# A change to a kernel

A Trainium2 kernel in Tile for eight cores. Each change is traced through the code before it is run; then its result is given, and at the end why.

## The inputs

From the reference program:

~~~python
kernel_name = 'mk_sandwich_d1_jaxref_r4_d23767'
_drawn_inputs = setup_float32
def setup_float32(seed: int=0):
    np.random.seed(seed)
    _w = jnp.asarray
    def _L0_attn_setup():
        import jax, jax.numpy as jnp
        import numpy as np
        def log_g(x):
            return jnp.where(x >= 0, jnp.log(jax.nn.relu(x) + 0.5), -jax.nn.softplus(-x))
        key = jax.random.key(0)
        k1, k2, k3 = jax.random.split(key, 3)
        B, S, D = (4, 1024, 512)
        D_INNER = int(D * 1.5)
        x = jax.random.normal(k1, (B, S, D), dtype=jnp.float32)
        w_hg = jax.random.normal(k2, (D, 2 * D_INNER), dtype=jnp.float32) * D ** (-0.5)
        w_out = jax.random.normal(k3, (D_INNER, D), dtype=jnp.float32) * D_INNER ** (-0.5)
        return {'x': x, 'w_hg': w_hg, 'w_out': w_out}
    _L0_attn_in = _L0_attn_setup()
    def _L0_ffn_setup():
        import jax, jax.numpy as jnp
        import numpy as np
        NUM_EXPERTS = 8
        TOP_K = 2
        EMB = 512
        MLP = 1024
        B, S = (4, 256)
        key = jax.random.key(0)
        ks = jax.random.split(key, 5)
        scale_x = 1.0
        return {'x': jax.random.normal(ks[0], (B, S, EMB), dtype=jnp.float32), 'gate_kernel': jax.random.normal(ks[1], (EMB, NUM_EXPERTS), dtype=jnp.float32) / np.sqrt(EMB), 'w0_kernel': jax.random.normal(ks[2], (NUM_EXPERTS, EMB, MLP), dtype=jnp.float32) / np.sqrt(EMB), 'w1_kernel': jax.random.normal(ks[3], (NUM_EXPERTS, EMB, MLP), dtype=jnp.float32) / np.sqrt(EMB), 'wo_kernel': jax.random.normal(ks[4], (NUM_EXPERTS, MLP, EMB), dtype=jnp.float32) / np.sqrt(MLP)}
    _L0_ffn_in = _L0_ffn_setup()
    _d = {'L0_attn_x': _L0_attn_in['x'], 'L0_attn_w_hg': _L0_attn_in['w_hg'], 'L0_attn_w_out': _L0_attn_in['w_out'], 'L0_ffn_gate_kernel': _L0_ffn_in['gate_kernel'], 'L0_ffn_w0_kernel': _L0_ffn_in['w0_kernel'], 'L0_ffn_w1_kernel': _L0_ffn_in['w1_kernel'], 'L0_ffn_wo_kernel': _L0_ffn_in['wo_kernel']}
    _x0 = _d['L0_attn_x']
    _d['L0_attn_x'] = jax.random.normal(jax.random.fold_in(jax.random.key(0), 1), (2, 1024, 512), dtype=_x0.dtype)
    del _x0
    return _d
def setup_float32(seed=0):
    import zlib
    import numpy as np
    out = dict(_drawn_inputs(seed))
    spreads = {}
    factors = {}
    for name, (base, spread) in spreads.items():
        noise = np.random.default_rng([zlib.crc32(name.encode()), seed]).standard_normal(out[name].shape)
        drawn = base * np.exp(spread * noise) if base else spread * noise
        out[name] = jnp.asarray(drawn.astype(out[name].dtype))
    for name, factor in factors.items():
        out[name] = (out[name] * factor).astype(out[name].dtype)
    return out
def setup_inputs():
    return {k: jnp.asarray(v).astype(jnp.bfloat16) for k, v in setup_float32(0).items()}
~~~

## The kernel

This version passes the check below.

~~~python
import numpy as np
from concourse import dve_ops, mybir
import concourse.bass as bass
from concourse.libnrt import PhysicalAddress, get_dma_mask_from_physical, logical_to_physical_core_id
BF = mybir.dt.bfloat16
F16 = mybir.dt.float16
F32 = mybir.dt.float32
I32 = mybir.dt.int32
U32 = mybir.dt.uint32
ALU = mybir.AluOpType
ACT = mybir.ActivationFunctionType
ET = mybir.EngineType
RG = [list(range(8))]
EPS = 1e-5
DEPTH = 4
NE = 4
W = 512
BIG = 3.38e38
YW = 1024 + W
def input_shard_spec():
    return {
        "L0_attn_x": ("core_a", ("core_b", "hbm"), None),
        "L0_ffn_w0_kernel": ("hbm", None, None),
        "L0_ffn_w1_kernel": ("hbm", None, None),
        "L0_ffn_wo_kernel": ("hbm", None, None),
    }
def kernel(tc, ins, outs):
    nc = tc.nc
    pe = nc.tensor
    x_in = ins["L0_attn_x"]
    whg_in = ins["L0_attn_w_hg"]
    wout_in = ins["L0_attn_w_out"]
    g_in = ins["L0_ffn_gate_kernel"]
    w0_in, w1_in, wo_in = ins["L0_ffn_w0_kernel"], ins["L0_ffn_w1_kernel"], ins["L0_ffn_wo_kernel"]
    out = outs[0]
    ctab = np.zeros((8, 20), np.float32)
    for c in range(8):
        for s in range(8):
            m = 1.0 if (s // 4 == c // 4 and s % 4 < c % 4) else 0.0
            ctab[c, s] = m
            ctab[c, 8 + s] = 1.0 - m
        ctab[c, 16:20] = NE * (c % 2) + np.arange(NE)
    ctab_t = nc.inline_tensor(ctab, name="ctab")
    sb_cm = tc.sbuf_pool(name="sb", bufs=1)
    sb = sb_cm.__enter__()
    at_cm = tc.sbuf_pool(name="at", bufs=1)
    ps_cm = tc.psum_pool(name="ps", bufs=1)
    ps = ps_cm.__enter__()
    at = at_cm.__enter__()
    chain = []
    def load(dst, src):
        d = nc.sync.dma_start(out=dst, in_=src)
        if len(chain) >= DEPTH:
            tc.add_manual_dep(d.ins, chain[-DEPTH].ins.name, mybir.DependencyInfo(mybir.DependencyClass.Sync, mybir.DependencyReason.DATA), reason="pace")
        chain.append(d)
    x_sb = sb.tile([128, 2, 512], BF, name="x_sb")
    nc.sync.dma_start(out=x_sb[:, 0], in_=x_in[0, 0:128])
    nc.scalar.dma_start(out=x_sb[:, 1], in_=x_in[0, 128:256])
    whg = at.tile([128, 4, 1536], BF, name="whg")
    whg_v = whg_in.rearrange("(k p) e -> p k e", p=128)
    for lo in (0, 384):
        nc.sync.dma_start(out=whg[:, :, lo:lo + 384], in_=whg_v[:, :, lo:lo + 384])
        nc.sync.dma_start(out=whg[:, :, 768 + lo:1152 + lo], in_=whg_v[:, :, 768 + lo:1152 + lo])
    wout = at.tile([128, 6, 512], BF, name="wout")
    nc.sync.dma_start(out=wout[:], in_=wout_in.rearrange("(k p) d -> p k d", p=128))
    gk = sb.tile([128, 4, 8], BF, name="gk")
    nc.scalar.dma_start(out=gk[:], in_=g_in.rearrange("(k p) e -> p k e", p=128))
    pid = nc.scalar.partition_id()
    cm = sb.tile([128, 20], F32, name="cm")
    nc.scalar.dma_start(out=cm[:], in_=ctab_t[bass.ds(pid, 1), :].to_broadcast([128, 20]))
    wts, walls = [], []
    for e in range(NE):
        wall = sb.tile([128, 24, 512], BF, name=f"wall_{e}")
        walls.append(wall)
        w0 = wall[:, 0:8].rearrange("p (k a) m -> p k (a m)", a=2)
        w1 = wall[:, 8:16].rearrange("p (k a) m -> p k (a m)", a=2)
        wo = wall[:, 16:24]
        for dst, srcw in ((w0, w0_in[e]), (w1, w1_in[e]), (wo, wo_in[e])):
            n = dst.shape[1]
            sv = srcw.rearrange("(k p) m -> p k m", p=128)
            for q in range(4):
                load(dst[:, q * n // 4:(q + 1) * n // 4], sv[:, q * n // 4:(q + 1) * n // 4])
        wts.append((w0, w1, wo))
    hb = [ps.tile([128, 512], F32, name=f"hb{i}") for i in range(4)]
    yb = [ps.tile([128, 512], F32, name=f"yb{i}") for i in range(2)]
    G = ps.tile([128, 512], F32, name="G")
    H0 = ps.tile([128, 4, 128], F16, name="H0")
    H = [H0[:], yb[1][:].bitcast(F16)[:, 0:512].rearrange("p (a b) -> p a b", a=4)]
    zb = sb.tile([128, 512], BF, name="zb")
    nc.vector.memset(zb[:], 0.0)
    def warm(n, rhs):
        for _ in range(n):
            pe.matmul(hb[3][:, 0:rhs.shape[1]], zb[:, 0:128], rhs, start=True, stop=True, skip_group_check=True)
    pe.matmul(G[:], zb[:, 0:128], zb[:], start=True, stop=True, skip_group_check=True)
    warm(8, zb[:])
    tiny = sb.tile([128, 1], F32, name="tiny")
    nc.vector.memset(tiny[:], 0.0)
    nc.scalar.activation(tiny[:], tiny[:], ACT.Sigmoid)
    nhalf = sb.tile([128, 1], F32, name="nhalf")
    nc.vector.memset(nhalf[:], -0.5)
    zeros = sb.tile([128, 256], F32, name="zeros")
    nc.vector.memset(zeros[:], 0.0)
    onesf = sb.tile([128, 9], F32, name="onesf")
    nc.vector.memset(onesf[:], 1.0)
    ones16 = sb.tile([128, 128], F16, name="ones16")
    nc.gpsimd.memset(ones16[:], 1.0)
    id16 = sb.tile([128, 128], F16, name="id16")
    nc.gpsimd.affine_select(out=id16[:], in_=ones16[:], pattern=[[-1, 128]], compare_op=ALU.is_equal, fill=0.0, base=0, channel_multiplier=1)
    ones = sb.tile([128, 128], BF, name="ones")
    nc.gpsimd.memset(ones[:], 1.0)
    tri = sb.tile([128, 128], BF, name="tri")
    nc.gpsimd.affine_select(out=tri[:], in_=ones[:], pattern=[[1, 128]], compare_op=ALU.is_gt, fill=0.0, base=0, channel_multiplier=-1)
    idb = sb.tile([128, 128], BF, name="idb")
    nc.gpsimd.affine_select(out=idb[:], in_=ones[:], pattern=[[-1, 128]], compare_op=ALU.is_equal, fill=0.0, base=0, channel_multiplier=1)
    def rstd(mv, nm):
        rs = sb.tile([128, 1], F32, name=f"rs_{nm}")
        ve = sb.tile([128, 1], F32, name=f"ve_{nm}")
        nc.vector.tensor_scalar(out=ve[:], in0=mv[:, 1:2], scalar1=EPS, scalar2=None, op0=ALU.add)
        nc.gpsimd.tensor_tensor(out=rs[:], in0=ve[:], in1=nhalf[:], op=ALU.pow)
        return rs
    def stats(srcap, nm):
        st = sb.tile([128, 6], F32, name=f"st_{nm}")
        mv = sb.tile([128, 2], F32, name=f"mv_{nm}")
        nc.vector.bn_stats(st[:], srcap)
        nc.vector.bn_aggr(mv[:], st[:])
        return mv, rstd(mv, nm)
    x1s = sb.tile([128, 2, 512], F32, name="x1s")
    x2n = sb.tile([128, 2, 512], F16, name="x2n")
    xpe = sb.tile([128, 2, 512], F16, name="xpe")
    ypo = sb.tile([128, 2, 512], BF, name="ypo")
    ype = sb.tile([128, 2, 512], BF, name="ype")
    xo = sb.tile([128, 2, 512], BF, name="xo")
    every = walls[0][:, 0:16].rearrange("p (r t) d -> p r t d", t=2)
    recv = sb.tile([96, 128], F16, name="recv")
    shift = sb.tile([128, 2], F32, name="shift")
    posm = sb.tile([128, 4, NE], F32, name="posm")
    w12 = sb.tile([128, 4, 2], F32, name="w12")
    slot = sb.tile([128, 4, 2], F32, name="slot")
    cnt_i = sb.tile([1, 16], I32, name="cnt_i")
    off_i = sb.tile([1, 8], I32, name="off_i")
    yp = sb.tile([128, 4, YW], BF, name="yp")
    mkz = sb.tile([128, 8, NE], BF, name="mkz")
    nc.vector.memset(mkz[:], 0.0)
    sA = sb.tile([128, 6, 9], F32, name="sA")
    sH = sb.tile([128, 6, 9], F32, name="sH")
    nc.vector.memset(sA[:], 0.0)
    nc.vector.memset(sH[:], 0.0)
    def to_pair(cc, dst, srcap, sem):
        for arm in tc.SwitchCoreId([ET.Pool], n=128):
            pa = PhysicalAddress.from_phys(arm.pa.phys ^ 1)
            cc.remote_dma(dst, srcap, remote_sem=sem, pid=pa.pnc, routing_id=pa.rid, dma_engine_mask=0xFFFF)
        cc.wait_inc(sem, 16, acquire=[dst])
    cc_cm = tc.collective(replica_groups=RG, shared_outs=[recv[:], xpe[:]], sems=3)
    cc = cc_cm.__enter__()
    xnT = at.tile([128, 4, 256], F16, name="xnT")
    for t in range(2):
        mv, rs = stats(x_sb[:, t], f"x{t}")
        xn = sb.tile([128, 512], F16, name=f"xn{t}")
        nc.vector.tensor_scalar(out=xn[:], in0=x_sb[:, t], scalar1=mv[:, 0:1], scalar2=rs[:], op0=ALU.subtract, op1=ALU.mult)
        for k in range(4):
            pe.transpose(H[t][:, k], xn[:, k * 128:(k + 1) * 128], id16[:])
        (nc.scalar.copy if t == 0 else nc.vector.tensor_copy)(xnT[:, :, t * 128:(t + 1) * 128], H[t])
    hl = at.tile([128, 6, 256], F16, name="hl")
    Ac = at.tile([128, 6, 256], F16, name="Ac")
    with tc.sbuf_pool(name="sc", bufs=3) as sc:
        for j in range(6):
            hg = hb[j % 3][:].rearrange("p (s c) -> p s c", s=2)
            for s in range(2):
                for k in range(4):
                    pe.matmul(hg[:, s], whg[:, k, s * 768 + j * 128:s * 768 + (j + 1) * 128], xnT[:, k], start=(k == 0), stop=(k == 3), skip_group_check=True)
            a = sc.tile([128, 256], F32, name="a")
            last_a = nc.scalar.activation(a[:], hg[:, 1], ACT.Sigmoid, scale=-1.0)
            sg = sc.tile([128, 2, 256], F32, name="sg")
            g = sc.tile([128, 256], F32, name="g")
            if j in (1, 2, 3):
                rl = sc.tile([128, 256], F32, name="rl")
                ng = sc.tile([128, 256], F32, name="ng")
                nc.scalar.activation(ng[:], hg[:, 0], ACT.Relu, scale=-1.0)
                nc.scalar.activation(rl[:], hg[:, 0], ACT.Relu)
                nc.scalar.activation(sg[:, 1], hg[:, 1], ACT.Sigmoid)
                nc.scalar.activation(sg[:, 0], ng[:], ACT.Sigmoid, scale=-1.0)
                nc.gpsimd.tensor_tensor(out=g[:], in0=rl[:], in1=sg[:, 0], op=ALU.add)
            else:
                nc.scalar.activation(sg[:], hg, ACT.Sigmoid)
                nc.vector.scalar_tensor_tensor(out=g[:], in0=hg[:, 0], scalar=0.5, in1=sg[:, 0], op0=ALU.add, op1=ALU.max)
            v = sc.tile([128, 256], F32, name="v")
            nc.gpsimd.tensor_tensor(out=v[:], in0=g[:], in1=sg[:, 1], op=ALU.mult)
            nc.vector.tensor_tensor_scan(out=Ac[:, j], data0=a[:], data1=zeros[:], initial=1.0, op0=ALU.mult, op1=ALU.add)
            nc.vector.tensor_tensor_scan(out=hl[:, j], data0=a[:], data1=v[:], initial=0.0, op0=ALU.mult, op1=ALU.add)
    ends = sb.tile([128, 12], F16, name="ends")
    nc.vector.tensor_copy(ends[:, 0:6], Ac[:, :, 255])
    nc.vector.tensor_copy(ends[:, 6:12], hl[:, :, 255])
    pe.transpose(H[0][0:12, 0], ends[:], id16[:])
    endsT = sb.tile([12, 128], F16, name="endsT")
    ecp = nc.vector.tensor_copy(endsT[:], H[0][0:12, 0])
    warm(12, hl[:, 5])
    inc = cc.remote_dma_broadcast_einops(recv[:], endsT[:], remote_sem=cc.sems[0], repeat="R p f -> S (R p) f")
    cc.wait_inc(cc.sems[0], inc, acquire=[recv[:]])
    def later(ins_):
        tc.add_manual_dep(ins_.ins, ecp.ins.name, mybir.DependencyInfo(mybir.DependencyClass.Sync, mybir.DependencyReason.DATA), reason="idle time")
    iota1 = sb.tile([128, 512], F16, name="iota1")
    later(nc.gpsimd.iota(iota1[:], pattern=[[1, 512]], base=1, channel_multiplier=0, allow_small_or_imprecise_dtypes=True))
    iota10 = sb.tile([128, 1024], F16, name="iota10")
    later(nc.gpsimd.iota(iota10[:], pattern=[[1, 1024]], base=1, channel_multiplier=0, allow_small_or_imprecise_dtypes=True))
    yz = nc.scalar.copy(yp[:].rearrange("p d (a b) -> p (d a) b", b=512), zb[:].unsqueeze(1).to_broadcast([128, 12, 512]))
    tc.add_manual_dep(yz.ins, last_a.ins.name, mybir.DependencyInfo(mybir.DependencyClass.Sync, mybir.DependencyReason.DATA), reason="idle time")
    for t in range(2):
        for j in range(6):
            pe.matmul(yb[t][:], hl[:, j, t * 128:(t + 1) * 128], wout[:, j], start=(j == 0), stop=False, skip_group_check=True)
    rps = H0[:, 0, 0:96].rearrange("p (a b) -> p a b", a=8)
    pe.transpose(H0[:, 0, 0:96], recv[:], id16[0:96, 0:96])
    for _ in range(6):
        pe.matmul(hb[3][:], recv[:], zb[0:96, :], start=True, stop=True, skip_group_check=True)
    rv = rps.rearrange("p r i -> p i r")
    cm_m = cm[:, 0:8].unsqueeze(1).to_broadcast([128, 6, 8])
    cm_n = cm[:, 8:16].unsqueeze(1).to_broadcast([128, 6, 8])
    nc.vector.tensor_tensor(out=sA[:, :, 1:9], in0=rv[:, 0:6], in1=cm_n, op=ALU.max)
    nc.vector.tensor_tensor(out=sH[:, :, 1:9], in0=rv[:, 6:12], in1=cm_m, op=ALU.mult)
    hin = sb.tile([128, 6, 9], F32, name="hin")
    nc.vector.tensor_tensor_scan(out=hin[:].rearrange("p a b -> p (a b)"), data0=sA[:].rearrange("p a b -> p (a b)"), data1=sH[:].rearrange("p a b -> p (a b)"), initial=0.0, op0=ALU.mult, op1=ALU.add)
    Ah = at.tile([128, 6, 256], F16, name="Ah")
    for j in range(6):
        if True:
            nc.vector.tensor_scalar(out=Ah[:, j], in0=Ac[:, j], scalar1=hin[:, j, 8:9], scalar2=None, op0=ALU.mult)
    for t in range(2):
        for j in range(6):
            pe.matmul(yb[t][:], Ah[:, j, t * 128:(t + 1) * 128], wout[:, j], start=False, stop=(j == 5), skip_group_check=True)
    warm(14, Ah[:, 5])
    x2T = at.tile([128, 4, 4, 128], F16, name="x2T")
    lp = G[:, 0:32].rearrange("p (t e) -> p t e", t=4)
    def logits(t, srcap, eng):
        for k in range(4):
            pe.transpose(H[t % 2][:, k], srcap[:, k * 128:(k + 1) * 128], id16[:])
        eng(x2T[:, t], H[t % 2])
        for k in range(4):
            pe.matmul(lp[:, t], x2T[:, t, k], gk[:, k], start=(k == 0), stop=(k == 3), skip_group_check=True)
    def half(t):
        mv, rs = stats(yb[t][:], f"o{t}")
        nc.vector.scalar_tensor_tensor(out=x1s[:, t], in0=yb[t][:], scalar=rs[:], in1=x_sb[:, t], op0=ALU.mult, op1=ALU.add)
        st = sb.tile([128, 6], F32, name=f"st_y{t}")
        mv2 = sb.tile([128, 2], F32, name=f"mv_y{t}")
        nc.vector.bn_stats(st[:], x1s[:, t])
        nc.vector.bn_aggr(mv2[:], st[:])
        return mv, rs, mv2
    def norm(t, mv2, cs):
        rs2 = rstd(mv2, f"y{t}")
        nc.vector.tensor_scalar(out=x2n[:, t], in0=x1s[:, t], scalar1=mv2[:, 0:1], scalar2=rs2[:], op0=ALU.subtract, op1=ALU.mult)
        to_pair(cc, xpe[:, t], x2n[:, t], cs)
    h0 = half(0)
    rs20 = rstd(h0[2], "y0")
    h1 = half(1)
    nc.vector.tensor_scalar(out=x2n[:, 0], in0=x1s[:, 0], scalar1=h0[2][:, 0:1], scalar2=rs20[:], op0=ALU.subtract, op1=ALU.mult)
    to_pair(cc, xpe[:, 0], x2n[:, 0], cc.sems[1])
    norm(1, h1[2], cc.sems[2])
    for t, hh in ((0, h0), (1, h1)):
        nc.gpsimd.tensor_tensor(out=shift[:, t:t + 1], in0=hh[0][:, 0:1], in1=hh[1][:], op=ALU.mult)
    for t in range(2):
        logits(t, x2n[:, t], nc.scalar.copy)
    logits(2, xpe[:, 0], nc.scalar.copy)
    warm(8, x2n[:, 1, 0:256])
    logits(3, xpe[:, 1], nc.vector.tensor_copy)
    lgb = sb.tile([128, 32], BF, name="lgb")
    nc.scalar.copy(lgb[:], G[:, 0:32])
    for _ in range(5):
        pe.matmul(hb[3][0:32, :], lgb[:], zb[:], start=True, stop=True, skip_group_check=True)
    mx = sb.tile([128, 4, 8], F32, name="mx")
    ix = sb.tile([128, 4, 8], U32, name="ix")
    for t in range(4):
        nc.vector.max(mx[:, t], lp[:, t])
        nc.vector.max_index(ix[:, t], mx[:, t], lp[:, t])
    dd = sb.tile([128, 4], F32, name="dd")
    nc.gpsimd.tensor_tensor(out=dd[:], in0=mx[:, :, 0], in1=mx[:, :, 1], op=ALU.subtract)
    nc.scalar.activation(w12[:, :, 0], dd[:], ACT.Sigmoid)
    nc.scalar.activation(w12[:, :, 1], dd[:], ACT.Sigmoid, scale=-1.0)
    nc.scalar.activation(tiny[:], w12[:, 0, 0:1], ACT.Silu)
    mjj = sb.tile([128, 4, 2, NE], BF, name="mjj")
    nc.vector.tensor_tensor(out=mjj[:], in0=cm[:, 16:20].unsqueeze(1).unsqueeze(1).to_broadcast([128, 4, 2, NE]), in1=ix[:, :, 0:2].unsqueeze(3).to_broadcast([128, 4, 2, NE]), op=ALU.is_equal)
    mk = mkz[:, 4:8]
    nc.vector.tensor_tensor(out=mk, in0=mjj[:, :, 0], in1=mjj[:, :, 1], op=ALU.add)
    rp = G[:, 32:52].rearrange("p (t e) -> p t e", t=5)
    for s_ in range(1, 5):
        pe.matmul(rp, ones[:], mkz[:, 4 - s_:9 - s_], start=(s_ == 1), stop=False, skip_group_check=True)
    pe.matmul(rp[:, 0:4], tri[:], mk, start=False, stop=True, skip_group_check=True)
    for _ in range(4):
        pe.matmul(hb[3][0:32, :], mkz[:].rearrange("p a b -> p (a b)"), zb[:], start=True, stop=True, skip_group_check=True)
    nc.vector.scalar_tensor_tensor(out=posm[:], in0=rp[:, 0:4], scalar=1.0, in1=mk, op0=ALU.add, op1=ALU.mult)
    nc.vector.tensor_scalar(out=cnt_i[:, 0:4], in0=rp[0:1, 4], scalar1=1.0, scalar2=None, op0=ALU.max)
    rsb = sb.tile([128, 5, NE], F32, name="rsb")
    nc.vector.tensor_copy(rsb[:], rp)
    xt = [x2n[:, 0], x2n[:, 1], xpe[:, 0], xpe[:, 1]]
    cc_cm.__exit__(None, None, None)
    at_cm.__exit__(None, None, None)
    ff_cm = tc.sbuf_pool(name="ff", bufs=2)
    ff = ff_cm.__enter__()
    srs = {}
    def shapes(eng, first, cols, top, nm):
        regs = [eng.alloc_register(f"{nm}{i}") for i in range(4)]
        eng.load(regs, cnt_i[0:1, cols:cols + 4])
        for i in range(4):
            c = eng.snap(regs[i], min_val=1, max_val=top)
            sr = eng.shape_register(first + i)
            eng.move_shape([sr], [[(1, c), (1, 1), (1, 1), (1, 1)]])
            srs[eng, first + i] = sr
    def dyn(eng, i, ap):
        return ap.shape_from_register(srs[eng, i])
    shapes(pe, 0, 0, W, "cntp")
    shapes(nc.scalar, 0, 0, W, "cnta")
    gb = [yb[0], yb[1], G]
    lb = hb + [G]
    lbn = [0]
    def onehots(e):
        P = [ff.tile([128, W], BF, name=f"P{t}") for t in range(4)]
        for t in range(4):
            o, i = P[t][:], iota1[:]
            if e > 0:
                o, i = dyn(nc.vector, e, o), dyn(nc.vector, e, i)
            nc.vector.tensor_scalar(out=o, in0=i, scalar1=posm[:, t, e:e + 1], scalar2=None, op0=ALU.is_equal)
        return P
    def gather(e, P, d, xg):
        z = gb[d % 3 if e == 0 else d % 2]
        for t in range(4):
            pe.matmul(dyn(pe, e, z[:]), xt[t][:, d * 128:(d + 1) * 128], dyn(pe, e, P[t][:]), start=(t == 0), stop=(t == 3), skip_group_check=True)
        if e == 0 or d % 2 == 0:
            nc.scalar.activation(dyn(nc.scalar, e, xg[:, d]), dyn(nc.scalar, e, z[:]), ACT.Copy)
        else:
            nc.vector.tensor_copy(dyn(nc.vector, e, xg[:, d]), dyn(nc.vector, e, z[:]))
    muls = []
    def L1(e, xg, fill):
        w0, w1, _ = wts[e]
        hT = ff.tile([128, 8, W], BF, name="hT")
        for m in range(8):
            h = [lb[lbn[0] % 5], lb[(lbn[0] + 1) % 5]]
            lbn[0] += 2
            for s, wt in ((0, w0), (1, w1)):
                for k in range(4):
                    pe.matmul(dyn(pe, e, h[s][:]), wt[:, k, m * 128:(m + 1) * 128], dyn(pe, e, xg[:, k]), start=(k == 0), stop=(k == 3), skip_group_check=True)
            sl_ = ff.tile([128, W], BF, name="sl", bufs=3)
            nc.scalar.activation(dyn(nc.scalar, e, sl_[:]), dyn(nc.scalar, e, h[0][:]), ACT.Silu)
            mul = nc.vector.custom_op(dve_ops.TENSOR_MUL_SAT, out=dyn(nc.vector, e, hT[:, m]), in0=dyn(nc.vector, e, sl_[:]), in1=dyn(nc.vector, e, h[1][:]), s0=BIG, s1=-BIG)
            muls.append(mul)
            for f in fill.get(m, ()):
                f()
        return hT
    def L2(e, hT, d):
        wo = wts[e][2]
        z = yb[d % 2] if e < 3 or d < 2 else hb[d - 2]
        for k in range(8):
            pe.matmul(dyn(pe, e, z[:]), wo[:, k, d * 128:(d + 1) * 128], dyn(pe, e, hT[:, k]), start=(k == 0), stop=(k == 7), skip_group_check=True)
        (nc.scalar.copy if d % 2 == 0 else nc.vector.tensor_copy)(yp[:, d, bass.ds(offs[d % 2][e], W)], z[:])
    P0 = onehots(0)
    shapes(nc.vector, 0, 0, W, "cntv")
    xgs = [ff.tile([128, 4, W], BF, name="xg", bufs=4) for _ in range(4)]
    for d in range(4):
        gather(0, P0, d, xgs[0])
    incl = sb.tile([128, 5], F32, name="incl")
    nc.vector.memset(incl[:, 0:1], 0.0)
    nc.vector.tensor_tensor_scan(out=incl[:, 1:5], data0=onesf[:, 0:4], data1=rsb[:, 4], initial=0.0, op0=ALU.mult, op1=ALU.add)
    nc.vector.tensor_copy(off_i[:, 0:4], incl[0:1, 0:4])
    cut = sb.tile([1, 4], F32, name="cut")
    nc.gpsimd.iota(cut[:], pattern=[[128, 4]], base=512, channel_multiplier=0, allow_small_or_imprecise_dtypes=True)
    fl = sb.tile([1, 4], F32, name="fl")
    nc.vector.tensor_tensor(out=fl[:], in0=incl[0:1, 4:5].to_broadcast([1, 4]), in1=cut[:], op=ALU.is_gt)
    nc.vector.tensor_scalar(out=cnt_i[:, 9:13], in0=fl[:], scalar1=511.0, scalar2=1.0, op0=ALU.mult, op1=ALU.add)
    gs = sb.tile([128, 4, NE], F32, name="gs")
    nc.vector.scalar_tensor_tensor(out=gs[:], in0=rsb[:, 0:4], scalar=1.0, in1=incl[:, 0:4].unsqueeze(1).to_broadcast([128, 4, NE]), op0=ALU.add, op1=ALU.add)
    gm = sb.tile([128, 4, 2, NE], F32, name="gm")
    nc.vector.tensor_tensor(out=gm[:], in0=gs[:].unsqueeze(2).to_broadcast([128, 4, 2, NE]), in1=mjj[:], op=ALU.mult)
    nc.vector.reduce_sum(slot[:].unsqueeze(3), gm[:], axis=mybir.AxisListType.X)
    offs = []
    for nm, eng in (("a", nc.scalar), ("v", nc.vector)):
        rg = [eng.alloc_register(f"off{nm}{e}") for e in range(4)]
        eng.load(rg, off_i[0:1, 0:4])
        offs.append([eng.snap(r, min_val=0, max_val=1024) for r in rg])
    C = ff.tile([128, 8, 512], F16, name="C", bufs=1)
    pas = []
    def cmat(t):
        pa = ff.tile([128, 1024], F16, name="pa", bufs=4)
        pb = ff.tile([128, 1024], F16, name="pb", bufs=4)
        for j, q in enumerate((pa, pb)):
            ci = nc.vector.tensor_scalar(out=q[:], in0=iota10[:], scalar1=slot[:, t, j:j + 1], scalar2=w12[:, t, j:j + 1], op0=ALU.is_equal, op1=ALU.mult)
            tc.add_manual_dep(ci.ins, muls[-1].ins.name, mybir.DependencyInfo(mybir.DependencyClass.Sync, mybir.DependencyReason.DATA), reason="order")
        nc.gpsimd.tensor_tensor(out=pa[:], in0=pa[:], in1=pb[:], op=ALU.add)
        pas.append(pa)
    def ctrans(t, hf):
        for sl in range(4):
            pe.transpose(H0[:, sl], pas[t][:, (hf * 4 + sl) * 128:(hf * 4 + sl + 1) * 128], id16[:])
        nc.scalar.copy(C[:, hf * 4:hf * 4 + 4, t * 128:(t + 1) * 128], H0[:])
    hts = []
    for e in range(4):
        fill = {m: [] for m in range(8)}
        if e < 3:
            Pn = onehots(e + 1)
            for d in range(4):
                fill[d].append(lambda e=e, d=d, Pn=Pn: gather(e + 1, Pn, d, xgs[e + 1]))
        if e > 0:
            for d in range(4):
                fill[4 + d].append(lambda e=e, d=d: L2(e - 1, hts[e - 1], d))
        if e in (1, 2):
            fill[1].append(lambda e=e: cmat(2 * e - 2))
            fill[5].append(lambda e=e: cmat(2 * e - 1))
        if e > 1:
            for m in range(4):
                fill[2 * m].append(lambda e=e, m=m: ctrans(2 * (e - 2) + m // 2, m % 2))
        hts.append(L1(e, xgs[e], fill))
    for d in range(4):
        L2(3, hts[3], d)
    shapes(pe, 4, 9, 512, "wid")
    shapes(nc.scalar, 4, 9, 512, "wida")
    c2_cm = tc.collective(replica_groups=RG, shared_outs=[ype[:], walls[0][:]], sems=6)
    c2 = c2_cm.__enter__()
    ysl = walls[1][:, 0:8]
    for sl in range(8):
        z = gb[sl % 3]
        for d in range(4):
            pe.matmul(z[:, d * 128:(d + 1) * 128], yp[:, d, sl * 128:(sl + 1) * 128], idb[:], start=True, stop=True, skip_group_check=True)
        if sl < 4:
            (nc.scalar.copy if sl % 2 == 0 else nc.vector.tensor_copy)(ysl[:, sl], z[:])
        else:
            nc.scalar.activation(dyn(nc.scalar, sl, ysl[:, sl]), dyn(nc.scalar, sl, z[:]), ACT.Copy)
    acc = [z[:] for z in hb]
    def combine(t):
        for sl in range(8):
            o, r = acc[t], ysl[:, sl]
            if sl >= 4:
                o, r = dyn(pe, sl, o), dyn(pe, sl, r)
            pe.matmul(o, C[:, sl, t * 128:(t + 1) * 128], r, start=(sl == 0), stop=False, skip_group_check=True)
    for t in (2, 3):
        combine(t)
        (nc.scalar.copy if t == 2 else nc.vector.tensor_copy)(ypo[:, t - 2], acc[t])
    for t in (0, 1):
        combine(t)
    for t in range(2):
        to_pair(c2, ype[:, t], ypo[:, t], c2.sems[t])
    ov = out.rearrange("b (q t p) d -> p (b q) t d", t=2, p=128)
    for t in range(2):
        pe.matmul(acc[t], idb[:], ype[:, t], start=False, stop=True, skip_group_check=True)
        mv, rs = stats(acc[t], f"f{t}")
        nb = sb.tile([128, 1], F32, name=f"nb{t}")
        nc.vector.scalar_tensor_tensor(out=nb[:], in0=mv[:, 0:1], scalar=rs[:], in1=shift[:, t:t + 1], op0=ALU.mult, op1=ALU.add)
        x2 = ff.tile([128, 512], F32, name="x2")
        nc.vector.scalar_tensor_tensor(out=x2[:], in0=acc[t], scalar=rs[:], in1=x1s[:, t], op0=ALU.mult, op1=ALU.add)
        nc.vector.tensor_scalar(out=xo[:, t], in0=x2[:], scalar1=nb[:], scalar2=None, op0=ALU.subtract)
    for t in range(2):
        for arm in tc.SwitchCoreId([ET.Pool], n=512):
            lgc = arm.logical
            r = lgc % 8
            par = arm.pa.node_id & 1
            p0 = logical_to_physical_core_id(lgc - r, par, trn_type="TRN2")
            if r:
                pa_ = PhysicalAddress.from_phys(p0, node_id=arm.pa.node_id)
                c2.remote_dma(every[:, r, t], xo[:, t], remote_sem=c2.sems[2 + 2 * t + r % 2], pid=pa_.pnc, routing_id=pa_.rid, dma_engine_mask=get_dma_mask_from_physical(arm.pa.phys, p0))
            else:
                for odd in range(2):
                    tot = sum(bin(get_dma_mask_from_physical(logical_to_physical_core_id(lgc + q, par, trn_type="TRN2"), p0)).count("1") for q in range(1, 8) if q % 2 == odd)
                    c2.wait_inc(c2.sems[2 + 2 * t + odd], tot, acquire=[every[:, q, t] for q in range(1, 8) if q % 2 == odd])
    for t in range(2):
        nc.sync.dma_start(out=ov[:, 0, t], in_=xo[:, t])
        nc.sync.dma_start(out=ov[:, 2:8:2, t], in_=every[:, 2:8:2, t])
        nc.scalar.dma_start(out=ov[:, 1:8:2, t], in_=every[:, 1:8:2, t])
    c2_cm.__exit__(None, None, None)
    ff_cm.__exit__(None, None, None)
    ps_cm.__exit__(None, None, None)
    sb_cm.__exit__(None, None, None)
~~~

## The check

Each version is built for the chip and then run in the instruction-level simulator with its race detector on. The run must end, and the outputs must be finite and agree with the reference within bounds. A version can fail by a data race, a semaphore race, a deadlock, NaN or inf, wrong values, a read of memory that it has not written, or a refusal by the build. The simulator fills memory that was never written with NaN and refuses most reads of bytes that still belong to an earlier tile. Tile gives a tile its slot at its first write; tiles of one tag take their slots in the order in which the code first writes them, while other ready work may be reordered; a deadlock over slots is found when the kernel is built.

## Change 1, to the kernel above

~~~diff
--- before.py
+++ after.py
@@ -64,10 +64,10 @@
     wout = at.tile([128, 6, 512], BF, name="wout")
     nc.sync.dma_start(out=wout[:], in_=wout_in.rearrange("(k p) d -> p k d", p=128))
     gk = sb.tile([128, 4, 8], BF, name="gk")
-    nc.scalar.dma_start(out=gk[:], in_=g_in.rearrange("(k p) e -> p k e", p=128))
-    pid = nc.scalar.partition_id()
+    nc.sync.dma_start(out=gk[:], in_=g_in.rearrange("(k p) e -> p k e", p=128))
+    pid = nc.sync.partition_id()
     cm = sb.tile([128, 20], F32, name="cm")
-    nc.scalar.dma_start(out=cm[:], in_=ctab_t[bass.ds(pid, 1), :].to_broadcast([128, 20]))
+    nc.sync.dma_start(out=cm[:], in_=ctab_t[bass.ds(pid, 1), :].to_broadcast([128, 20]))
     wts, walls = [], []
     for e in range(NE):
         wall = sb.tile([128, 24, 512], BF, name=f"wall_{e}")
@@ -84,8 +84,9 @@
     hb = [ps.tile([128, 512], F32, name=f"hb{i}") for i in range(4)]
     yb = [ps.tile([128, 512], F32, name=f"yb{i}") for i in range(2)]
     G = ps.tile([128, 512], F32, name="G")
-    H0 = ps.tile([128, 4, 128], F16, name="H0")
-    H = [H0[:], yb[1][:].bitcast(F16)[:, 0:512].rearrange("p (a b) -> p a b", a=4)]
+    CP = ps.tile([128, 512], F32, name="CP")
+    H0 = CP[:].bitcast(F16)[:, 0:512].rearrange("p (a b) -> p a b", a=4)
+    H = [H0, yb[1][:].bitcast(F16)[:, 0:512].rearrange("p (a b) -> p a b", a=4)]
     zb = sb.tile([128, 512], BF, name="zb")
     nc.vector.memset(zb[:], 0.0)
     def warm(n, rhs):
@@ -131,7 +132,7 @@
     ype = sb.tile([128, 2, 512], BF, name="ype")
     xo = sb.tile([128, 2, 512], BF, name="xo")
     every = walls[0][:, 0:16].rearrange("p (r t) d -> p r t d", t=2)
-    recv = sb.tile([96, 128], F16, name="recv")
+    recv = sb.tile([48, 256], F16, name="recv")
     shift = sb.tile([128, 2], F32, name="shift")
     posm = sb.tile([128, 4, NE], F32, name="posm")
     w12 = sb.tile([128, 4, 2], F32, name="w12")
@@ -163,13 +164,22 @@
     hl = at.tile([128, 6, 256], F16, name="hl")
     Ac = at.tile([128, 6, 256], F16, name="Ac")
     with tc.sbuf_pool(name="sc", bufs=3) as sc:
-        for j in range(6):
+        hgs, aa = [], []
+        def project(j):
             hg = hb[j % 3][:].rearrange("p (s c) -> p s c", s=2)
             for s in range(2):
                 for k in range(4):
                     pe.matmul(hg[:, s], whg[:, k, s * 768 + j * 128:s * 768 + (j + 1) * 128], xnT[:, k], start=(k == 0), stop=(k == 3), skip_group_check=True)
             a = sc.tile([128, 256], F32, name="a")
-            last_a = nc.scalar.activation(a[:], hg[:, 1], ACT.Sigmoid, scale=-1.0)
+            nc.scalar.activation(a[:], hg[:, 1], ACT.Sigmoid, scale=-1.0)
+            nc.vector.tensor_tensor_scan(out=Ac[:, j], data0=a[:], data1=zeros[:], initial=1.0, op0=ALU.mult, op1=ALU.add)
+            hgs.append(hg)
+            aa.append(a)
+        project(0)
+        for j in range(6):
+            if j < 5:
+                project(j + 1)
+            hg, a = hgs[j], aa[j]
             sg = sc.tile([128, 2, 256], F32, name="sg")
             g = sc.tile([128, 256], F32, name="g")
             if j in (1, 2, 3):
@@ -181,18 +191,15 @@
                 nc.scalar.activation(sg[:, 0], ng[:], ACT.Sigmoid, scale=-1.0)
                 nc.gpsimd.tensor_tensor(out=g[:], in0=rl[:], in1=sg[:, 0], op=ALU.add)
             else:
-                nc.scalar.activation(sg[:], hg, ACT.Sigmoid)
+                last_a = nc.scalar.activation(sg[:], hg, ACT.Sigmoid)
                 nc.vector.scalar_tensor_tensor(out=g[:], in0=hg[:, 0], scalar=0.5, in1=sg[:, 0], op0=ALU.add, op1=ALU.max)
             v = sc.tile([128, 256], F32, name="v")
-            nc.gpsimd.tensor_tensor(out=v[:], in0=g[:], in1=sg[:, 1], op=ALU.mult)
-            nc.vector.tensor_tensor_scan(out=Ac[:, j], data0=a[:], data1=zeros[:], initial=1.0, op0=ALU.mult, op1=ALU.add)
+            (nc.vector if j == 5 else nc.gpsimd).tensor_tensor(out=v[:], in0=g[:], in1=sg[:, 1], op=ALU.mult)
             nc.vector.tensor_tensor_scan(out=hl[:, j], data0=a[:], data1=v[:], initial=0.0, op0=ALU.mult, op1=ALU.add)
-    ends = sb.tile([128, 12], F16, name="ends")
-    nc.vector.tensor_copy(ends[:, 0:6], Ac[:, :, 255])
-    nc.vector.tensor_copy(ends[:, 6:12], hl[:, :, 255])
-    pe.transpose(H[0][0:12, 0], ends[:], id16[:])
-    endsT = sb.tile([12, 128], F16, name="endsT")
-    ecp = nc.vector.tensor_copy(endsT[:], H[0][0:12, 0])
+    pe.transpose(H0[0:6, 0], Ac[:, :, 255], id16[:])
+    pe.transpose(H0[0:6, 1], hl[:, :, 255], id16[:])
+    endsT = sb.tile([6, 256], F16, name="endsT")
+    ecp = nc.vector.tensor_copy(endsT[:], H0[0:6, 0:2].rearrange("p a b -> p (a b)"))
     warm(12, hl[:, 5])
     inc = cc.remote_dma_broadcast_einops(recv[:], endsT[:], remote_sem=cc.sems[0], repeat="R p f -> S (R p) f")
     cc.wait_inc(cc.sems[0], inc, acquire=[recv[:]])
@@ -207,15 +214,15 @@
     for t in range(2):
         for j in range(6):
             pe.matmul(yb[t][:], hl[:, j, t * 128:(t + 1) * 128], wout[:, j], start=(j == 0), stop=False, skip_group_check=True)
-    rps = H0[:, 0, 0:96].rearrange("p (a b) -> p a b", a=8)
-    pe.transpose(H0[:, 0, 0:96], recv[:], id16[0:96, 0:96])
+    for i in range(2):
+        pe.transpose(H0[:, i, 0:48], recv[:, i * 128:(i + 1) * 128], id16[0:48, 0:48])
     for _ in range(6):
-        pe.matmul(hb[3][:], recv[:], zb[0:96, :], start=True, stop=True, skip_group_check=True)
-    rv = rps.rearrange("p r i -> p i r")
+        pe.matmul(hb[3][:], recv[:, 0:128], zb[0:48, :], start=True, stop=True, skip_group_check=True)
+    rv = [H0[:, i, 0:48].rearrange("p (r i) -> p i r", r=8) for i in range(2)]
     cm_m = cm[:, 0:8].unsqueeze(1).to_broadcast([128, 6, 8])
     cm_n = cm[:, 8:16].unsqueeze(1).to_broadcast([128, 6, 8])
-    nc.vector.tensor_tensor(out=sA[:, :, 1:9], in0=rv[:, 0:6], in1=cm_n, op=ALU.max)
-    nc.vector.tensor_tensor(out=sH[:, :, 1:9], in0=rv[:, 6:12], in1=cm_m, op=ALU.mult)
+    nc.vector.tensor_tensor(out=sA[:, :, 1:9], in0=rv[0], in1=cm_n, op=ALU.max)
+    nc.vector.tensor_tensor(out=sH[:, :, 1:9], in0=rv[1], in1=cm_m, op=ALU.mult)
     hin = sb.tile([128, 6, 9], F32, name="hin")
     nc.vector.tensor_tensor_scan(out=hin[:].rearrange("p a b -> p (a b)"), data0=sA[:].rearrange("p a b -> p (a b)"), data1=sH[:].rearrange("p a b -> p (a b)"), initial=0.0, op0=ALU.mult, op1=ALU.add)
     Ah = at.tile([128, 6, 256], F16, name="Ah")
@@ -227,31 +234,34 @@
             pe.matmul(yb[t][:], Ah[:, j, t * 128:(t + 1) * 128], wout[:, j], start=False, stop=(j == 5), skip_group_check=True)
     warm(14, Ah[:, 5])
     x2T = at.tile([128, 4, 4, 128], F16, name="x2T")
-    lp = G[:, 0:32].rearrange("p (t e) -> p t e", t=4)
+    lps = [hb[0][:, 0:8], hb[1][:, 0:8], hb[2][:, 0:8], G[:, 0:8]]
     def logits(t, srcap, eng):
         for k in range(4):
             pe.transpose(H[t % 2][:, k], srcap[:, k * 128:(k + 1) * 128], id16[:])
         eng(x2T[:, t], H[t % 2])
         for k in range(4):
-            pe.matmul(lp[:, t], x2T[:, t, k], gk[:, k], start=(k == 0), stop=(k == 3), skip_group_check=True)
-    def half(t):
-        mv, rs = stats(yb[t][:], f"o{t}")
+            pe.matmul(lps[t], x2T[:, t, k], gk[:, k], start=(k == 0), stop=(k == 3), skip_group_check=True)
+    def bn(t, srcap, nm):
+        st = sb.tile([128, 6], F32, name=f"st_{nm}{t}")
+        mv = sb.tile([128, 2], F32, name=f"mv_{nm}{t}")
+        nc.vector.bn_stats(st[:], srcap)
+        nc.vector.bn_aggr(mv[:], st[:])
+        return mv, rstd(mv, f"{nm}{t}")
+    def resid(t, rs):
         nc.vector.scalar_tensor_tensor(out=x1s[:, t], in0=yb[t][:], scalar=rs[:], in1=x_sb[:, t], op0=ALU.mult, op1=ALU.add)
-        st = sb.tile([128, 6], F32, name=f"st_y{t}")
-        mv2 = sb.tile([128, 2], F32, name=f"mv_y{t}")
-        nc.vector.bn_stats(st[:], x1s[:, t])
-        nc.vector.bn_aggr(mv2[:], st[:])
-        return mv, rs, mv2
-    def norm(t, mv2, cs):
-        rs2 = rstd(mv2, f"y{t}")
+    def norm(t, mv2, rs2):
         nc.vector.tensor_scalar(out=x2n[:, t], in0=x1s[:, t], scalar1=mv2[:, 0:1], scalar2=rs2[:], op0=ALU.subtract, op1=ALU.mult)
-        to_pair(cc, xpe[:, t], x2n[:, t], cs)
-    h0 = half(0)
-    rs20 = rstd(h0[2], "y0")
-    h1 = half(1)
-    nc.vector.tensor_scalar(out=x2n[:, 0], in0=x1s[:, 0], scalar1=h0[2][:, 0:1], scalar2=rs20[:], op0=ALU.subtract, op1=ALU.mult)
+    with tc.manual_schedule(engines={ET.DVE, ET.Pool}):
+        h0 = bn(0, yb[0][:], "o")
+        h1 = bn(1, yb[1][:], "o")
+        resid(0, h0[1])
+        y0 = bn(0, x1s[:, 0], "y")
+        resid(1, h1[1])
+        y1 = bn(1, x1s[:, 1], "y")
+        norm(0, *y0)
     to_pair(cc, xpe[:, 0], x2n[:, 0], cc.sems[1])
-    norm(1, h1[2], cc.sems[2])
+    norm(1, *y1)
+    to_pair(cc, xpe[:, 1], x2n[:, 1], cc.sems[2])
     for t, hh in ((0, h0), (1, h1)):
         nc.gpsimd.tensor_tensor(out=shift[:, t:t + 1], in0=hh[0][:, 0:1], in1=hh[1][:], op=ALU.mult)
     for t in range(2):
@@ -259,15 +269,19 @@
     logits(2, xpe[:, 0], nc.scalar.copy)
     warm(8, x2n[:, 1, 0:256])
     logits(3, xpe[:, 1], nc.vector.tensor_copy)
-    lgb = sb.tile([128, 32], BF, name="lgb")
-    nc.scalar.copy(lgb[:], G[:, 0:32])
+    lgb = sb.tile([128, 8], BF, name="lgb")
+    nc.scalar.copy(lgb[:], lps[3])
     for _ in range(5):
-        pe.matmul(hb[3][0:32, :], lgb[:], zb[:], start=True, stop=True, skip_group_check=True)
+        pe.matmul(hb[3][0:8, :], lgb[:], zb[:], start=True, stop=True, skip_group_check=True)
     mx = sb.tile([128, 4, 8], F32, name="mx")
     ix = sb.tile([128, 4, 8], U32, name="ix")
-    for t in range(4):
-        nc.vector.max(mx[:, t], lp[:, t])
-        nc.vector.max_index(ix[:, t], mx[:, t], lp[:, t])
+    with tc.manual_schedule(engines={ET.DVE}):
+        for t in range(3):
+            nc.vector.max(mx[:, t], lps[t])
+        for t in range(3):
+            nc.vector.max_index(ix[:, t], mx[:, t], lps[t])
+        nc.vector.max(mx[:, 3], lps[3])
+        nc.vector.max_index(ix[:, 3], mx[:, 3], lps[3])
     dd = sb.tile([128, 4], F32, name="dd")
     nc.gpsimd.tensor_tensor(out=dd[:], in0=mx[:, :, 0], in1=mx[:, :, 1], op=ALU.subtract)
     nc.scalar.activation(w12[:, :, 0], dd[:], ACT.Sigmoid)
@@ -293,18 +307,18 @@
     ff_cm = tc.sbuf_pool(name="ff", bufs=2)
     ff = ff_cm.__enter__()
     srs = {}
-    def shapes(eng, first, cols, top, nm):
-        regs = [eng.alloc_register(f"{nm}{i}") for i in range(4)]
-        eng.load(regs, cnt_i[0:1, cols:cols + 4])
-        for i in range(4):
+    def shapes(eng, first, cols, n, top, nm):
+        regs = [eng.alloc_register(f"{nm}{i}") for i in range(n)]
+        eng.load(regs, cnt_i[0:1, cols:cols + n])
+        for i in range(n):
             c = eng.snap(regs[i], min_val=1, max_val=top)
             sr = eng.shape_register(first + i)
             eng.move_shape([sr], [[(1, c), (1, 1), (1, 1), (1, 1)]])
             srs[eng, first + i] = sr
     def dyn(eng, i, ap):
         return ap.shape_from_register(srs[eng, i])
-    shapes(pe, 0, 0, W, "cntp")
-    shapes(nc.scalar, 0, 0, W, "cnta")
+    shapes(pe, 0, 0, 1, W, "cntp")
+    shapes(nc.scalar, 0, 0, 4, W, "cnta")
     gb = [yb[0], yb[1], G]
     lb = hb + [G]
     lbn = [0]
@@ -348,10 +362,11 @@
             pe.matmul(dyn(pe, e, z[:]), wo[:, k, d * 128:(d + 1) * 128], dyn(pe, e, hT[:, k]), start=(k == 0), stop=(k == 7), skip_group_check=True)
         (nc.scalar.copy if d % 2 == 0 else nc.vector.tensor_copy)(yp[:, d, bass.ds(offs[d % 2][e], W)], z[:])
     P0 = onehots(0)
-    shapes(nc.vector, 0, 0, W, "cntv")
+    shapes(nc.vector, 0, 0, 4, W, "cntv")
     xgs = [ff.tile([128, 4, W], BF, name="xg", bufs=4) for _ in range(4)]
     for d in range(4):
         gather(0, P0, d, xgs[0])
+    shapes(pe, 1, 1, 3, W, "cntq")
     incl = sb.tile([128, 5], F32, name="incl")
     nc.vector.memset(incl[:, 0:1], 0.0)
     nc.vector.tensor_tensor_scan(out=incl[:, 1:5], data0=onesf[:, 0:4], data1=rsb[:, 4], initial=0.0, op0=ALU.mult, op1=ALU.add)
@@ -360,6 +375,7 @@
     nc.gpsimd.iota(cut[:], pattern=[[128, 4]], base=512, channel_multiplier=0, allow_small_or_imprecise_dtypes=True)
     fl = sb.tile([1, 4], F32, name="fl")
     nc.vector.tensor_tensor(out=fl[:], in0=incl[0:1, 4:5].to_broadcast([1, 4]), in1=cut[:], op=ALU.is_gt)
+    nc.vector.tensor_scalar(out=cnt_i[:, 4:8], in0=fl[:], scalar1=127.0, scalar2=1.0, op0=ALU.mult, op1=ALU.add)
     nc.vector.tensor_scalar(out=cnt_i[:, 9:13], in0=fl[:], scalar1=511.0, scalar2=1.0, op0=ALU.mult, op1=ALU.add)
     gs = sb.tile([128, 4, NE], F32, name="gs")
     nc.vector.scalar_tensor_tensor(out=gs[:], in0=rsb[:, 0:4], scalar=1.0, in1=incl[:, 0:4].unsqueeze(1).to_broadcast([128, 4, NE]), op0=ALU.add, op1=ALU.add)
@@ -372,6 +388,7 @@
         eng.load(rg, off_i[0:1, 0:4])
         offs.append([eng.snap(r, min_val=0, max_val=1024) for r in rg])
     C = ff.tile([128, 8, 512], F16, name="C", bufs=1)
+    nc.gpsimd.memset(C[:, 4:8], 0.0)
     pas = []
     def cmat(t):
         pa = ff.tile([128, 1024], F16, name="pa", bufs=4)
@@ -382,10 +399,22 @@
         nc.gpsimd.tensor_tensor(out=pa[:], in0=pa[:], in1=pb[:], op=ALU.add)
         pas.append(pa)
     def ctrans(t, hf):
-        for sl in range(4):
-            pe.transpose(H0[:, sl], pas[t][:, (hf * 4 + sl) * 128:(hf * 4 + sl + 1) * 128], id16[:])
-        nc.scalar.copy(C[:, hf * 4:hf * 4 + 4, t * 128:(t + 1) * 128], H0[:])
+        for q in range(4):
+            sl = hf * 4 + q
+            o, i = CP[:, q * 128:(q + 1) * 128], id16[:]
+            if hf:
+                o, i = dyn(pe, 4 + sl, o), dyn(pe, 4 + sl, i)
+            pe.matmul(o, pas[t][:, sl * 128:(sl + 1) * 128], i, start=True, stop=True, skip_group_check=True)
+        if hf == 0:
+            nc.scalar.copy(C[:, 0:4, t * 128:(t + 1) * 128], CP[:].rearrange("p (a b) -> p a b", a=4))
+        else:
+            for q in range(4):
+                nc.scalar.activation(dyn(nc.scalar, 8 + q, C[:, 4 + q, t * 128:(t + 1) * 128]), dyn(nc.scalar, 8 + q, CP[:, q * 128:(q + 1) * 128]), ACT.Copy)
     hts = []
+    shapes(pe, 4, 9, 4, 512, "wid")
+    shapes(pe, 8, 4, 4, 128, "widp")
+    shapes(nc.scalar, 4, 9, 4, 512, "wida")
+    shapes(nc.scalar, 8, 4, 4, 128, "widb")
     for e in range(4):
         fill = {m: [] for m in range(8)}
         if e < 3:
@@ -404,15 +433,16 @@
         hts.append(L1(e, xgs[e], fill))
     for d in range(4):
         L2(3, hts[3], d)
-    shapes(pe, 4, 9, 512, "wid")
-    shapes(nc.scalar, 4, 9, 512, "wida")
-    c2_cm = tc.collective(replica_groups=RG, shared_outs=[ype[:], walls[0][:]], sems=6)
+    c2_cm = tc.collective(replica_groups=RG, shared_outs=[ype[:], walls[0][:]], sems=4)
     c2 = c2_cm.__enter__()
     ysl = walls[1][:, 0:8]
     for sl in range(8):
         z = gb[sl % 3]
         for d in range(4):
-            pe.matmul(z[:, d * 128:(d + 1) * 128], yp[:, d, sl * 128:(sl + 1) * 128], idb[:], start=True, stop=True, skip_group_check=True)
+            o, i = z[:, d * 128:(d + 1) * 128], idb[:]
+            if sl > 4:
+                o, i = dyn(pe, 4 + sl, o), dyn(pe, 4 + sl, i)
+            pe.matmul(o, yp[:, d, sl * 128:(sl + 1) * 128], i, start=True, stop=True, skip_group_check=True)
         if sl < 4:
             (nc.scalar.copy if sl % 2 == 0 else nc.vector.tensor_copy)(ysl[:, sl], z[:])
         else:
@@ -424,39 +454,38 @@
             if sl >= 4:
                 o, r = dyn(pe, sl, o), dyn(pe, sl, r)
             pe.matmul(o, C[:, sl, t * 128:(t + 1) * 128], r, start=(sl == 0), stop=False, skip_group_check=True)
-    for t in (2, 3):
-        combine(t)
-        (nc.scalar.copy if t == 2 else nc.vector.tensor_copy)(ypo[:, t - 2], acc[t])
-    for t in (0, 1):
-        combine(t)
+    with tc.manual_schedule(engines={ET.PE}):
+        for t in (2, 0, 3, 1):
+            combine(t)
+    nc.scalar.copy(ypo[:, 0], acc[2])
+    nc.scalar.copy(ypo[:, 1], acc[3])
     for t in range(2):
         to_pair(c2, ype[:, t], ypo[:, t], c2.sems[t])
     ov = out.rearrange("b (q t p) d -> p (b q) t d", t=2, p=128)
-    for t in range(2):
-        pe.matmul(acc[t], idb[:], ype[:, t], start=False, stop=True, skip_group_check=True)
-        mv, rs = stats(acc[t], f"f{t}")
-        nb = sb.tile([128, 1], F32, name=f"nb{t}")
-        nc.vector.scalar_tensor_tensor(out=nb[:], in0=mv[:, 0:1], scalar=rs[:], in1=shift[:, t:t + 1], op0=ALU.mult, op1=ALU.add)
-        x2 = ff.tile([128, 512], F32, name="x2")
-        nc.vector.scalar_tensor_tensor(out=x2[:], in0=acc[t], scalar=rs[:], in1=x1s[:, t], op0=ALU.mult, op1=ALU.add)
-        nc.vector.tensor_scalar(out=xo[:, t], in0=x2[:], scalar1=nb[:], scalar2=None, op0=ALU.subtract)
-    for t in range(2):
-        for arm in tc.SwitchCoreId([ET.Pool], n=512):
+    with tc.manual_schedule(engines={ET.DVE}):
+        for t in range(2):
+            pe.matmul(acc[t], idb[:], ype[:, t], start=False, stop=True, skip_group_check=True)
+            mv, rs = stats(acc[t], f"f{t}")
+            nb = sb.tile([128, 1], F32, name=f"nb{t}")
+            nc.vector.scalar_tensor_tensor(out=nb[:], in0=mv[:, 0:1], scalar=rs[:], in1=shift[:, t:t + 1], op0=ALU.mult, op1=ALU.add)
+            x2 = ff.tile([128, 512], F32, name="x2")
+            nc.vector.scalar_tensor_tensor(out=x2[:], in0=acc[t], scalar=rs[:], in1=x1s[:, t], op0=ALU.mult, op1=ALU.add)
+            nc.vector.tensor_scalar(out=xo[:, t], in0=x2[:], scalar1=nb[:], scalar2=None, op0=ALU.subtract)
+    for t in range(2):
+        for arm in tc.SwitchCoreId([ET.Pool, ET.SP, ET.Activation], n=512):
             lgc = arm.logical
             r = lgc % 8
             par = arm.pa.node_id & 1
             p0 = logical_to_physical_core_id(lgc - r, par, trn_type="TRN2")
             if r:
                 pa_ = PhysicalAddress.from_phys(p0, node_id=arm.pa.node_id)
-                c2.remote_dma(every[:, r, t], xo[:, t], remote_sem=c2.sems[2 + 2 * t + r % 2], pid=pa_.pnc, routing_id=pa_.rid, dma_engine_mask=get_dma_mask_from_physical(arm.pa.phys, p0))
+                c2.remote_dma(every[:, r, t], xo[:, t], remote_sem=c2.sems[2 + t], pid=pa_.pnc, routing_id=pa_.rid, dma_engine_mask=get_dma_mask_from_physical(arm.pa.phys, p0))
             else:
-                for odd in range(2):
-                    tot = sum(bin(get_dma_mask_from_physical(logical_to_physical_core_id(lgc + q, par, trn_type="TRN2"), p0)).count("1") for q in range(1, 8) if q % 2 == odd)
-                    c2.wait_inc(c2.sems[2 + 2 * t + odd], tot, acquire=[every[:, q, t] for q in range(1, 8) if q % 2 == odd])
-    for t in range(2):
-        nc.sync.dma_start(out=ov[:, 0, t], in_=xo[:, t])
-        nc.sync.dma_start(out=ov[:, 2:8:2, t], in_=every[:, 2:8:2, t])
-        nc.scalar.dma_start(out=ov[:, 1:8:2, t], in_=every[:, 1:8:2, t])
+                tot = sum(bin(get_dma_mask_from_physical(logical_to_physical_core_id(lgc + q, par, trn_type="TRN2"), p0)).count("1") for q in range(1, 8))
+                c2.wait_inc(c2.sems[2 + t], tot, acquire=[every[:, 1:8, t]])
+                nc.sync.dma_start(out=ov[:, 0, t], in_=xo[:, t])
+                nc.sync.dma_start(out=ov[:, 1:4, t], in_=every[:, 1:4, t])
+                nc.scalar.dma_start(out=ov[:, 4:8, t], in_=every[:, 4:8, t])
     c2_cm.__exit__(None, None, None)
     ff_cm.__exit__(None, None, None)
     ps_cm.__exit__(None, None, None)
~~~

### Trace

**Step 1. The hunks in order.**
- `gk`, `cm` and `partition_id` move from the ACT queue to SP.
- PSUM: tile `H0` becomes `CP`, 512 fp32, with `H0` now an F16 view of its first 256 words.
- `recv` becomes [48, 256].
- Projection is pipelined by one trip through `project(j)`, and the `Ac` scan moves into it. `last_a` moves, and `v` of j = 5 goes to VectorE.
- `ends` is dropped: two transposes read `Ac[:, :, 255]` and `hl[:, :, 255]`, and `endsT` is [6, 256].
- Logits go to `hb[0..2]` and `G`. `half` is split, with manual schedules on DVE and Pool.
- `shapes` takes a count `n`, PE loads in two parts, and registers 8 to 11 are new. `cnt_i[:, 4:8]` is new.
- `C[:, 4:8]` is zeroed, and `ctrans` uses matmuls with dynamic width. The `ysl` transposes for sl > 4 use dynamic width.
- The combine order is 2, 0, 3, 1. The second collective has 4 semaphores, and output DMAs sit in the leader's arm.

**Step 2. PSUM space and the alias.** Banks: `hb` 4, `yb` 2, `G` 1, `CP` 1, which is 8 of 8. `H0` was one padded bank before, so nothing grows. `H0` is now an access pattern, and every use indexes it (`H0[:, i, ...]` or `H0[0:6, ...]`) or goes through `H[0]`; no `H0[:]` remains, since `ctrans` was rewritten to `CP`. The names resolve.

**Step 3. Projection pipeline.** Could a bank or an `a` slot be overwritten early? Order: project(0), project(1), body 0, project(2), body 1, project(3), body 2. project(3) writes `hb[0]`, last read by body 0, which precedes it in code. Its `a` is the fourth of three slots and needs the slot of trip 0, freed by the `hl` scan of j = 0, again earlier. At j = 4, project(5) takes `hb[2]` from trip 2, already consumed. At j = 5 no project runs. `hgs[j]` and `aa[j]` match. No slot waits on a later instruction.
`last_a` is assigned at j = 0, 4 and 5, so `yz` depends on j = 5. VectorE takes `g` and `sg[:, 1]` from SBUF, both starting at partition 0, so there is no quadrant split.

**Step 4. Carry exchange.** `Ac[:, :, 255]` is [128, 6], so the transpose gives [6, 128] F16 in `H0[0:6, 0]`; `hl` fills `H0[0:6, 1]`. Can the paired 2-byte writes land wrongly? The Trainium skill's PSUM page says a 2-byte transpose writes two slots as one word, and unit-step even runs on a 4-byte boundary land properly. The runs are 128 at byte 0 and byte 256. The copy to `endsT` reads columns 0 to 255, all written.
Eight cores times 6 rows is 48 rows of `recv`, row r*6 + i. The back transposes give [128, 48] with column r*6 + i, even runs again. `"p (r i) -> p i r", r=8` gives [128, 6, 8], matching `sA[:, :, 1:9]` and `cm_n`. `rv[0]` is decay and `rv[1]` state, matching the max and mult. The warm matmul uses K = 48 on both operands.

**Step 5. Normalisation order.** DVE order is o0, o1, resid 0, y0, resid 1, y1, norm 0; Pool order is pow o0, o1, y0, y1. resid 0 needs pow o0, which needs ve o0, earlier on DVE. pow y1 needs ve y1, and norm 0 needs pow y0. The two orders have no cycle. `h0` is `(mv, rs)`, so `hh[0]` and `hh[1]` keep their meaning. The tile names `st_o0`, `st_y0` and so on differ.

**Step 6. Logits.** `lps[0..2]` start accumulation in banks whose projection readers are finished by tracked dependencies. `warm` uses only `hb[3]`. `lps[3]` is `G[:, 0:8]`; later `rp` starts a group at `G[:, 32:52]`, which clears bits of the bank but not data, as the PSUM page states. That group is ordered by `mk` after every max_index in any case. `lgb` [128, 8] gives 8 output partitions, matching `hb[3][0:8, :]`. The manual DVE order puts t = 3 last, and nothing waits backwards.

**Step 7. Shape registers.** PE gets 0 before `gather(0)`, then 1 to 3 from `cnt_i[1:4]` before any `gather(1)`. Registers 4 to 7 come from `cnt_i[9:13]` and 8 to 11 from `cnt_i[4:8]`; both writes stand before the loads in code. Slice widths: `cols:cols + n` is 0:1, 0:4, 1:4, 9:13, 4:8, all within 16. Register names `cntp`, `cntq`, `wid`, `widp`, `wida`, `widb` differ. Whether twelve shape registers exist per engine is not shown; the Trainium skill does not say.

**Step 8. Dynamic `ctrans`.** `fl[i]` is total > 512 + 128i, so slot block 4 + i has width 128 or 1. For hf = 1, q = 0, sl = 4 the register is `4 + sl` = 8, and ACT uses `8 + q` = 8; q = 3 gives 11 on both. ACT therefore reads only columns the matmul wrote. Is the rest of `C[:, 4 + q]` read unwritten by `combine`? `nc.gpsimd.memset(C[:, 4:8], 0.0)` covers it before. With width 1 the block holds no slot, so zeros are right. The matmul is pas.T times identity in fp32, F16 on both operands, legal and exact. `pas` exists: e = 2 uses cmat 0 and 1, e = 3 uses 2 and 3.

**Step 9. `ysl`.** For sl = 5, 6, 7 the registers are 9, 10, 11. Width 1 writes z columns 0, 128, 256, 384; the ACT copy with register sl has width 1 and reads column 0 only. Width 128 writes all 512 and the copy reads 512. Both derive from the same `fl`. `combine` reads `ysl` at that same width. The transposes of sl = 4 stay full. Column 0 meets zero weights and finite `yp`.

**Step 10. Combine and pair.** Each `acc[t]` is its own bank, started at sl = 0 at full width. Reordering t mixes no groups. `ypo` copies follow t = 2 and 3. The last DVE block runs t = 0 fully before t = 1, and each wait on another engine is on Pool or PE work of the same t.

**Step 11. Output.** Semaphore indices are `2 + t`, so 2 and 3 of 4. Could another increment meet the wait? All seven senders of half t raise only `sems[2 + t]`, and the wait asks for the sum of all seven masks, so it passes only when all have landed. `acquire=[every[:, 1:8, t]]` covers both DMA reads, 1:4 and 4:8; block 0 comes from `xo`. SP and ACT are listed in the switch, so their DMAs may stand in the arm. Leader's wait on t = 0 does not hold a sender back, since the collective's opening and the leader's pair sends stand before it. Cores other than the leader no longer store; formerly they stored their own `walls[0]` contents in blocks 1 to 7, which cannot have been the compared result.

**Step 12. SP loads.** `pid` is read on `nc.sync` and used by an SP DMA, so register and queue agree.

**Step 13. Weighing.** No fault was reached. The riskiest new access is the read of `C[:, 4:8]` beyond the dynamic width, closed by the memset of `C[:, 4:8]`. The remaining doubt is builder behaviour: register capacity and DMAs inside a switch arm on three engines. The forecast is a pass.

Verdict before the run: it passes the check (chance of passing: 75 in 100).

### Result

The version was refused by the build.

~~~text
AssertionError: this matmul with shape_from_register operands is refused. Verified on hardware, with 128 partitions in rhs and in out at tile_position (0, 0): bf16 without a perf_mode; fp8 DoubleRow / DoubleRowSwInterleave without is_transpose. Got perf_mode=None, rhs dtype float16, 128 partitions in rhs and 128 in out at (0, 0), is_transpose=false on TRN2
~~~

## Trying a fix

The message refuses a matmul with shape-register operands whose rhs is float16; without a `perf_mode` only bf16 is accepted. Its 128 partitions in rhs and in out and its (0, 0) position meet the stated form. In `ctrans`, for `hf` = 1, `dyn(pe, 4 + sl, i)` is applied to `id16[:]`, the moving operand, declared `F16`. The change introduced this when it replaced fixed `pe.transpose` calls with dynamic matmuls. The repair has to supply a bf16 moving operand: `idb` is the same 128 by 128 identity in `BF`. `pas` may stay `F16`, because it is stationary, as `xt` is in `gather` and `C` in `combine`. The other dynamic PE sites already move bf16: `P`, `xg`, `hT`, `ysl` and, in the `ysl` loop, `idb`.

~~~diff
--- before.py
+++ after.py
@@ -402,5 +402,5 @@
         for q in range(4):
             sl = hf * 4 + q
-            o, i = CP[:, q * 128:(q + 1) * 128], id16[:]
+            o, i = CP[:, q * 128:(q + 1) * 128], idb[:]
             if hf:
                 o, i = dyn(pe, 4 + sl, o), dyn(pe, 4 + sl, i)
~~~

The dynamic `ctrans` matmul now has bf16 in rhs, 128 partitions and no `perf_mode`, which is the accepted form. Zeros and ones are exact in bf16, so the fp32 product still equals the F16 weights, and no space is added. Mixed F16 and bf16 operands already pass in `gather`. A fault hidden behind the refusal remains possible: twelve shape registers, the DMAs inside the switch arm, or the manual schedules. A pass is more likely than not. Chance of passing: 76 in 100.

The patched version passed the check.

The run confirms that the build accepts the patched `ctrans` and that the whole version passes; it was not run on a chip. The patch cures the fault: the moving operand now has an accepted dtype, and no order is added. It gives up no part of the change. The `hf` = 0 matmuls, which are not register-shaped, change operand too; no run shows whether they needed it. The code shows no other place to mend.

## Why change 1 failed

The deciding rule comes from the message: without a perf_mode, bf16 is the verified dtype of the moving operand in a shape-register matmul that spans all partitions. In the passing kernel `id16` fed `H0[:, sl]` through static transposes, with no `dyn`, so the rule was not touched. Since the build refuses the version, no program exists.

The trace in hindsight. Step 8 went wrong: "The matmul is pas.T times identity in fp32, F16 on both operands, legal and exact." Exactness holds; legality was asserted, with nothing cited for a register-shaped moving operand. The step read the dtype correctly and then did not compare it with the other `dyn` matmuls. That comparison was available in the code, where among the `dyn` matmuls `ctrans` alone moved an F16 operand. The exact rule is not printed before the message, but this odd one out pointed at the place to doubt.

Step 13 put the remaining doubt on register capacity and on DMAs in a switch arm; the patched version passed with both, so neither was the fault. Step 11 treated the `wait_inc` as something that "passes"; by default it executes nothing, and later accesses to `every[:, 1:8, t]` wait. Its count is unaffected. The runs showed no second fault.

To carry over. When a matmul takes `shape_from_register` operands, as where one replaces a static PE transpose, check the rhs dtype against the forms the builder accepts: without a perf_mode the message lists bf16, and float16 was refused here.
